# Layer norm, multi-head attention and top-2 mixture of experts, summed

A Trainium2 kernel in raw Bass, and a series of changes to it. Each change is traced through the code, then its result is given.

The kernel normalises 16 tiles of 128 rows, projects them on the tensor engine to queries, keys, values and gate logits, and picks two of eight experts per row. Rows are gathered by expert into 39 tiles, multiplied by expert weights that are split into high and low parts, stored to `y_dram`, and added by accumulating transfers onto the input rows in `acc`. Attention runs over four batches of eight units: score maxima enter the queries either through `max_rows` and `move_max` or directly, then come logits, exponentials, value sums and the output projection, whose tiles are added to the rows of `acc`, written to `res` and stored. The PSUM banks of `ps_r` and, at first, `ps_o` are handed out in the order of the list `ring`. Each engine runs its own program, and named counting semaphores such as `freed_by_act`, `misc_filled`, `max_moved`, `o_kept` and `last_made` are what orders them.

## The inputs

The reference program's inputs, by name, type and shape:

~~~text
L0_attn_x: float32 [4, 512, 512]
L0_attn_Wqk_w: float32 [128, 512]
L0_attn_Wqk_b: float32 [128]
L0_attn_Wv_w: float32 [64, 512]
L0_attn_Wv_b: float32 [64]
L0_attn_Wo_w: float32 [512, 64]
L0_attn_Wo_b: float32 [512]
L0_ffn_W_gate: float32 [512, 8]
L0_ffn_b_gate: float32 [8]
L0_ffn_W_e: float32 [8, 512, 512]
L0_ffn_b_e: float32 [8, 512]
~~~

## The kernel

This version passes the check below. Parts that the changes do not touch are left out, as marked.

~~~python
from contextlib import ExitStack
import concourse.bass as bass
from concourse import mybir
F32 = mybir.dt.float32
F32R = mybir.dt.float32r
BF16 = mybir.dt.bfloat16
F16 = mybir.dt.float16
I32 = mybir.dt.int32
U32 = mybir.dt.uint32
ALU = mybir.AluOpType
ACT = mybir.ActivationFunctionType
AX = mybir.AxisListType
P = 128
B, N, D = 4, 512, 512
T = B * N
NT = T // P
KC = D // P
H, HE = 8, 8
HD = H * HE
G = 2
HG = H // G
NE, F = 8, 512
QT = N // P
NS = (2 * T + NE * (P - 1)) // P
NSE = NS + NS % 2
NF = 8
NC = 2 * NT
EPS = 1e-5
BY_128 = 1.5 * 2.0 ** 30
VC = HE + 1
V0 = 2 * HD
GC = V0 + H * VC
PW = GC + NE
RI = 6
RW = 5
RING = 3
GROUPS = ((0, 2), (2, 4), (4, 6), (6, 8), (8, 12), (12, 16))
RX = 14
XF = 12
LATE = 4
NW = 2 * LATE
SCALES_AT = {0: 4, 2: 5}
SPLIT_STEP = dict(zip((5, 7, 9, 11, 13, 15), range(NW - 2)))
W_STEP = {0: 0, 1: 1, 3: 2, 5: 3, 7: 4, 9: 5, 11: 6, 12: 7}
LATE_STEP = {13: (LATE,), 14: (LATE + 1,), 15: (LATE + 2, LATE + 3)}
TOPS_AT = {8: (0,), **{i: (2 * i - 17, 2 * i - 16) for i in range(9, NT)}}
AFTER = NE - 1
K_LAY, Q_LAY = (0, 1, 1, 1), (0, 2, 0, 2)
FREE_0, FREE_1 = NT, 2 * NT
SCORES_AT = 5, 21
FIRST_UNIT_AT = NS - 2
assert SCORES_AT[0] + H * QT // 2 <= SCORES_AT[1] and SCORES_AT[1] + H * QT // 2 <= FIRST_UNIT_AT
TURNED_AT = {(0, 1): ("max", 1, 1), (0, 5): ("k", 3, 0), (0, 7): ("q", 3, 0), (1, 0): ("max", 2, 0), (1, 1): ("k", 3, 1), (1, 4): ("q", 3, 1), (1, 7): ("max", 2, 1), (2, 7): ("max", 3, 0), (3, 3): ("max", 3, 1)}
OUT_AT = (("o", 1), ("turn", 3), ("out", 5), ("out", 5), ("out", 7), ("out", 7))
LAST_OUT_AT = (("o", 2), ("turn", 3), ("out", 4), ("out", 4), ("out", 6), ("out", 7))
TURNS_AT = {18: ("k", 1), 20: ("q", 1), 32: ("k", 2), 34: ("q", 2)}
SCORES_IN = (0, 0, 2, 2, 2, 2, 1, 2, 1, 2, 1, 0, 1, 1, 2, 1, 2, 0, 2, 0, 1, 2, 0, 2, 1, 1, 1, 1, 2, 0, 1, 1, 1, 2, 2, 0, 2, 1, 2, 2, 2, 1, 1, 1, 0, 2, 0, 2, 1, 2, 1, 2, 0, 0, 0, 0, 0, 0, 0, 0, 0, 0, 0, 0)
FREE_AT = {e: (2 * T + (e + 1) * (P - 1)) // P for e in (3, 4, 5)}
BY_ROWS = [(b, g) for b in range(B - 1) for g in range(G)]
def attention_and_experts(nc, x, wqk, bqk, wv, bv, wo, bo, wg, bg, we, be, out):
    x_rows = x.rearrange("b n d -> (b n) d")
    out_rows = out.rearrange("b n d -> (b n) d")
    xn_dram = nc.dram_tensor("xn_rows", (T, D), F32).ap()
    y_dram = nc.dram_tensor("expert_rows", (NS * P, F), F32).ap()
    ctx = ExitStack()
    with ctx:
        def sb(name, shape, dt, where=ctx):
            return where.enter_context(nc.sbuf_tensor(name, shape, dt))
        def sem(name):
            return ctx.enter_context(nc.semaphore(name))
        ident = sb("ident", [P, P], F32)
# ... lines 72 to 162 left out
        ps_l = ctx.enter_context(nc.psum_tensor("ps_l", [P, 4, 512], F32))
        ps_r = ctx.enter_context(nc.psum_tensor("ps_r", [P, RING, 512], F32))
        ps_o = ctx.enter_context(nc.psum_tensor("ps_o", [P, 512], F32))
# ... lines 166 to 240 left out
        def first_values(b):
            return v_first[:, b - 1] if b else v_first_0[:]
        def second_values(b):
            return v_second[:, QT * (b - 1):QT * b] if b else v_second_0[:]
# ... lines 245 to 254 left out
        def tile_jobs(n):
            if n in TURNS_AT:
                kind, b = TURNS_AT[n]
                return [(kind, b, g) for g in range(G)]
            return {14: [("max", 0, 0)], 22: [("max", 0, 1)], 30: [("max", 1, 0)],
                    FIRST_UNIT_AT: [("first", 0, j) for j in range(HG)]}.get(n, [])
        def batch_scores(b, first, count):
            return [("score", b, HG * (a // (HG * QT)) + a % HG, a // HG % QT) for a in range(first, first + count)]
        def tile_scores(n):
            for b in range(2):
                k = n - SCORES_AT[b]
                if 0 <= k < H * QT // 2 and k % 2 == 0:
                    return batch_scores(b, 2 * k, HG)
            return []
        def tile_maxima(n):
            for b in range(2):
                k = n - SCORES_AT[b]
                if 0 <= k < H * QT // 2:
                    return batch_scores(b, 2 * k, 2)
            return []
        def spread_scores():
            halves = [[] for t in range(2 * 2 * HG * B)]
            left = [("score", b, g * HG + j, i) for b in range(2, B) for g in range(G) for i in range(QT) for j in range(HG)]
            for t, count in enumerate(SCORES_IN):
                for _ in range(count):
                    taken = [item[2] % HG for item in halves[t]] + [2 * (t % 2), 2 * (t % 2) + 1]
                    item = [item for item in left if item[2] % HG not in taken][0]
                    left.remove(item)
                    halves[t].append(item)
            return halves
        half_scores = spread_scores()
        TAIL = ("o", 0), ("o", 1), ("turn", 0), ("out", 0), ("turn", 1), ("out", 1), ("out", 2), ("out", 3), ("out", 4)
        LAST = 2 * HG * B - 1
        query_halves = [slice(N // 2 * part, N // 2 * (part + 1)) for part in range(2)]
        ring = [("k", 0, 0), ("k", 0, 1), ("q", 0, 0), ("q", 0, 1)]
        for n in range(NS):
            ring += tile_scores(n) + tile_jobs(n)
        for b in range(B):
            for u in range(2 * HG):
                t = 2 * (2 * HG * b + u)
                ring += half_scores[t] + unit_jobs(b, u) + half_scores[t + 1]
        in_tiles = 4 + sum(len(tile_scores(n) + tile_jobs(n)) for n in range(NS))
        last_jobs = [job for u in range(HG, 2 * HG) for job in unit_jobs(B - 1, u)]
        in_bank = {item: n % (RING + 1) if n < in_tiles else (n - in_tiles) % RING for n, item in enumerate(ring)}
        in_bank |= {job: n % (RING - 1) for n, job in enumerate(last_jobs)}
        user_before = {item: [other for other in ring[:n] if in_bank[other] == in_bank[item]][-1:] for n, item in enumerate(ring)}
        KEPT = ("k", "q", "max", "turn", "first")
# ... lines 302 to 306 left out
        def ring_bank(item):
            return ps_r[:, in_bank[item], :] if in_bank[item] < RING else ps_o[:]
        def wait_kept(eng, item):
            if item[0] in KEPT:
                eng.wait_ge(freed_by_act, act_no[item] + 1)
            else:
                eng.wait_ge(freed_by_dve, dve_no[item] + 1)
        def wait_bank(eng, item):
            for other in user_before[item]:
                wait_kept(eng, other)
        def wait_moved(eng, b, g):
            eng.wait_ge(max_moved, 16 * 2 * QT * (G * b + g + 1))
        def wait_filled(eng, job):
            eng.wait_ge(misc_filled, misc_no[job] + 1)
        def wait_tail(eng, kind, part):
            eng.wait_ge(misc_filled, len(misc_no) + TAIL.index((kind, part)) + 1)
        first_half_2 = ps_r[:, in_bank[ring[0]], 0:D // 2]
        def logit_pair(half):
            return (ps_t, ps_y)[half]
        def last_sums(part):
            return (ps_o[:], ps_r[:, RING - 1, :])[part]
        def tail_bank(i):
            return (ps_l[:, 2, :], ps_r[:, 2, :], ps_o[:], ps_l[:, 3, :], ps_r[:, 0, :])[i]
        def v_columns(ap):
            return ap[:, :, V0:GC].rearrange("p c (h e) -> p c h e", e=VC)
        ramp_ps, lower_ps = ps_t[:, 0, 0:NSE], ps_t[:, 0, NE * NE:2 * NE * NE].rearrange("p (e f) -> p e f", e=NE)
        pairs_ps, tokens_ps = ps_t[:, 0, P:2 * P], ps_t[:, 0, 3 * P + 2 * NC:3 * P + 3 * NC]
        ramp_pairs = pairs_ps.bitcast(F16).rearrange("p (c k) -> p c k", k=2)
        token_pairs = tokens_ps[:, 0:NC // 2].bitcast(F16).rearrange("p (j k) -> p j k", k=2)
        place = ps_t[:, 0, 2 * P:2 * P + NT * NE].rearrange("p (i e) -> p i e", e=NE)
        slot_f = ps_t[:, 0, 3 * P:3 * P + NC].rearrange("p (r i) -> p r i", r=2)
        assert NSE <= NE * NE and 2 * NE * NE <= P and NT * NE <= P and T <= 2 ** 11 and (NT - 2) % 2 == 0
        slot_t = ps_t[:, 0, 3 * P + NC:3 * P + 2 * NC].rearrange("p (r i) -> p r i", r=2)
        wp_ps = ps_r[:, 0:2, :].rearrange("p a (c n) -> p (a c) n", c=2)[:, :, 0:3 * HD]
        def x_buf(i):
            at = i % RX
            if at < RI:
                return row_in[:, at, :]
            return w_split[:, NE - 1, (at - RI) // KC, (at - RI) % KC, :].bitcast(F32)
        def x_landed(eng, i):
            eng.wait_ge(x_in[i % RX], 16 * (i // RX + 1))
# ... lines 348 to 354 left out
        def by_columns(w):
            return w[:].rearrange("k (p c) -> k c p", c=KC)
        def weight_buf(n):
            return w_split[:, NE - 2, 0, n, :].bitcast(F32)
        def norm_group(i):
            return [first <= i < end for first, end in GROUPS].index(True)
        def lay_out(eng, step, steps, b, which):
            s, first, hi_at, lo_at, laid = ((0, 0.0, (2, 10), 18, q_laid[b]) if which == "q" else
                                            (1, 1.0, (2, 18), 10, k_laid[b]))
            exact = proj[:, QT * b:QT * (b + 1), 0:2 * HD].rearrange("p i (h e s) -> p i h e s", e=HE, s=2)[:, :, :, :, s]
            heads = lay[(Q_LAY if which == "q" else K_LAY)[b]][:].rearrange("p i (h c) -> p i h c", c=32)
            for at in hi_at:
                eng.tensor_copy(heads[:, :, :, at:at + HE].bitcast(F32R), exact).then_inc(step, 1)
            eng.memset(heads[:, :, :, 0:2], first).then_inc(step, 1)
            steps[0] += 3
            eng.wait_ge(step, steps[0])
            eng.tensor_tensor(heads[:, :, :, lo_at:lo_at + HE], exact, heads[:, :, :, hi_at[0]:hi_at[0] + HE],
                              ALU.subtract).then_inc(laid, 1)
        block = ctx.enter_context(nc.Block())
        @block.sync
        def _(sp):
            def load_x(i):
                if i >= RX:
                    sp.wait_ge(xn_made, i - RX + 1)
                sp.dma_start(x_buf(i), x_rows[i * P:(i + 1) * P, :]).then_inc(x_in[i % RX], 16)
            def load_w(c):
                if c >= RW:
                    sp.wait_ge(w_hi_made, c - RW + 1)
                e, half = divmod(c, 2)
                src = we[e].rearrange("(c p) h -> p c h", p=P)[:, 2 * half:2 * half + 2, :]
                sp.dma_start(w_split[:, e, 1, 2 * half:2 * half + 2, :].bitcast(F32), src).then_inc(w_in[c % RW], 16)
            def load_late(e):
                if e == NE - 1:
                    sp.wait_ge(xn_made, RX)
                sp.dma_start(w_split[:, e, 1, :, :].bitcast(F32), we[e].rearrange("(c p) h -> p c h", p=P)).then_inc(late_in[e - LATE], 16)
            for i in range(XF):
                load_x(i)
            for i in range(NT):
                sp.wait_ge(xn_made, i + 1)
                sp.dma_start(xn_dram[i * P:(i + 1) * P, :], row_mid[:, i % 4, :]).then_inc(xn_out[i % 4], 16)
                if i + XF < NT:
                    load_x(i + XF)
# ... lines 397 to 400 left out
            def load_bias_e(k):
                es = slice(NE // 2 * k, NE // 2 * (k + 1))
                sp.dma_start(bias_e[:, es, :], be[es, :].rearrange("(a e) h -> a e h", a=1).to_broadcast([P, NE // 2, F])).then_inc(bias_e_in[k], 16)
            sp.wait_ge(projected, NT)
            sp.wait_ge(proj_kept, NT)
            load_bias_e(0)
            sp.wait_ge(rows_turned, 2)
            load_bias_e(1)
            def move_max(b, g):
                if (b, g) != (0, 0):
                    sp.wait_ge(max_moved, 16 * 2 * QT * (G * b + g))
                wait_kept(sp, ("max", b, g))
                for s in range(2):
                    for i in range(QT):
                        rows = slice((s * QT + i) * HG, (s * QT + i + 1) * HG)
                        sp.dma_start(q_t[b][s:P:32, g, i * P:(i + 1) * P].bitcast(F32), max_rows[rows, g, :].bitcast(F32)).then_inc(max_moved, 16)
            def load_acc(i):
                sp.dma_start(acc[:, i, :], x_rows[i * P:(i + 1) * P, :]).then_inc(acc_in[i], 16)
            MOVES_AT = {15: (0, 0), 23: (0, 1), 31: (1, 0)}
            ACC_AT = {FREE_AT[3] - 1: range(0, 7), FREE_AT[4] - 1: range(7, 15), FREE_AT[5] - 1: range(15, NT)}
            for n in range(NS):
                sp.wait_ge(y_done, n + 1)
                sp.dma_start(y_dram[n * P:(n + 1) * P, :], row_mid[:, n % 4, :]).then_inc(y_out[n % 4], 16)
                if n in MOVES_AT:
                    move_max(*MOVES_AT[n])
                for i in ACC_AT.get(n, ()):
                    load_acc(i)
            def store(i):
                if i < NT - QT:
                    wait_kept(sp, ("out", i // QT, i % QT))
                elif i < NT - 1:
                    sp.wait_ge(res_made, i - (NT - QT) + 1)
                else:
                    for part in range(2):
                        sp.wait_ge(last_made, part + 1)
                        cs = query_halves[part]
                        sp.dma_start(out_rows[i * P:(i + 1) * P, cs], res[:, i % 4, cs]).then_inc(res_out[i % 4], 16)
                    return
                sp.dma_start(out_rows[i * P:(i + 1) * P, :], res[:, i % 4, :]).then_inc(res_out[i % 4], 16)
            move_max(1, 1)
            move_max(2, 0)
            for i in range(NT):
                if i == 2:
                    move_max(2, 1)
                store(i)
            for s in range(4):
                sp.wait_ge(res_out[s], 16 * (NT // 4 + (s == (NT - 1) % 4)))
        @block.gpsimd
        def _(pool):
            steps = [0]
            def link(ins):
                steps[0] += 1
                ins.then_inc(pool_step, 1)
                pool.wait_ge(pool_step, steps[0])
            link(pool.memset(ident[:], 0.0))
            pool.affine_select(out=ident[:], in_=ident[:], compare_op=ALU.not_equal, fill=1.0, base=0,
                               pattern=[[-1, P]], channel_multiplier=1).then_inc(consts_ready, 1)
            pool.memset(eps_t[:], EPS).then_inc(consts_ready, 1)
            link(pool.memset(ones[:], 1.0))
# ... lines 460 to 467 left out
            def root(g):
                ts = slice(*GROUPS[g])
                pool.wait_ge(var_ready, g + 1)
                link(pool.tensor_scalar(small[:, 0, ts], mv[:, ts, 1], EPS, None, ALU.add))
                pool.tensor_tensor(small[:, 2, ts], small[:, 0, ts], small[:, 4, ts], ALU.pow).then_inc(root_ready, 1)
            def pool_scales(g):
                ts = slice(*GROUPS[g])
                mean, d, r, a, s = mv[:, ts, 0], small[:, 0, ts], small[:, 2, ts], small[:, 1, ts], small[:, 3, ts]
                pool.wait_ge(var_ready, g + 1)
                link(pool.tensor_scalar(d, mv[:, ts, 1], EPS, None, ALU.add))
                link(pool.tensor_tensor(r, d, small[:, 4, ts], ALU.pow))
                link(pool.tensor_tensor(a, r, d, ALU.mult))
                link(pool.tensor_tensor(d, a, r, ALU.mult))
                link(pool.tensor_scalar(a, d, 0.5, -1.5, ALU.mult, ALU.add))
                link(pool.tensor_tensor(s, a, r, ALU.mult))
                pool.tensor_tensor(small[:, 6, ts], mean, s, ALU.mult).then_inc(norm_ready, 1)
                pool.tensor_scalar(small[:, 5, ts], s, -1.0, None, ALU.mult).then_inc(norm_ready, 1)
            def low_half(c):
                e, half = divmod(c, 2)
                pool.wait_ge(w_in[c % RW], 16 * (c // RW + 1))
                pool.wait_ge(w_hi_made, c + 1)
                cs = slice(2 * half, 2 * half + 2)
                pool.tensor_tensor(w_split[:, e, 1, cs, :], w_split[:, e, 1, cs, :].bitcast(F32), w_split[:, e, 0, cs, :].bitcast(F32),
                                   ALU.subtract).then_inc(w_lo_made, 1)
# ... lines 492 to 494 left out
            pool.memset(one_row, 1.0).then_inc(sums_ready, 1)
            link(pool.memset(small[:, 4, :], -0.5))
            root(0)
            root(1)
            pool_scales(2)
            pool_scales(3)
            pool.wait_ge(wo_in, 16)
            pool.tensor_copy(weight_buf(2).rearrange("p (c r k) -> p c r k", c=KC, r=2),
                             weight_buf(3)[:, 0:KC * HD].rearrange("p (c k) -> p c k", c=KC).unsqueeze(2).to_broadcast([P, KC, 2, HD])).then_inc(wo_doubled, 1)
            pool.wait_ge(consts_ready, 6)
            pool.tensor_copy(ramp_2[:], ramp[:].unsqueeze(2).to_broadcast([P, P, 2])).then_inc(pairs_ready, 1)
            pool.tensor_copy(token_2[:], token_i[:]).then_inc(pairs_ready, 1)
            for c in range(NW - 1):
                if c in SCALES_AT:
                    pool_scales(SCALES_AT[c])
                low_half(c)
            pool.wait_ge(projected, NT)
            pool.wait_ge(proj_kept, NT)
            pool.wait_ge(ramp_ready, 4)
            link(pool.memset(lay_0[:], 0.0))
            lay_out(pool, pool_step, steps, 0, "k")
            low_half(NW - 1)
            wait_filled(pool, ("k", 0, 1))
            lay_out(pool, pool_step, steps, 0, "q")
            for s in range(4):
                pool.wait_ge(xn_out[s], 16 * NT // 4)
            pool.wait_ge(xn_made, NT)
            pool.wait_ge(gather_ready, 1)
            def gather(n):
                if n >= RI:
                    pool.wait_ge(rows_turned, n - RI + 1)
                pool.indirect_dma_start(row_in[:, n % RI, :], None, xn_dram,
                                        bass.IndirectOffsetOnAxis(ap=gather_i[:, n:n + 1], axis=0)).then_inc(rows_in[n % RI], 16)
            for n in range(RI):
                if n == 3:
                    pool.wait_ge(experts_known, 1)
                    pool.wait_ge(gather_ready, 2)
                gather(n)
            pool.wait_ge(half_bias, 1)
            def widen(b):
                tiles = slice(QT * b, QT * (b + 1))
                heads = proj[:, tiles, V0:GC].rearrange("p i (g j e) -> p i g j e", g=G, e=VC)
                pool.tensor_copy(first_values(b)[:, :, 0:VC], heads[:, 0, 0]).then_inc(values_wide, 1)
                pool.tensor_copy(second_values(b)[:, :, :, VC:2 * VC], heads[:, :, 1]).then_inc(values_wide, 1)
            for n in range(NS):
                if n == 10:
                    pool.memset(v_first_0[:, :, VC:2 * VC], 0.0).then_inc(values_wide, 1)
                    pool.memset(v_second_0[:, :, :, 0:VC], 0.0).then_inc(values_wide, 1)
                    widen(0)
# ... lines 544 to 547 left out
                if n == FREE_0 - 1:
                    pool.wait_ge(y_made, FREE_0)
                    link(pool.memset(lay_1[:], 0.0))
                    lay_out(pool, pool_step, steps, 1, "k")
# ... lines 552 to 564 left out
            lay_out(pool, pool_step, steps, 3, "q")
            pool.wait_ge(y_made, NS)
            pool.memset(v_first[:, :, :, VC:2 * VC], 0.0).then_inc(values_wide, 1)
            pool.memset(v_second[:, :, :, 0:VC], 0.0).then_inc(values_wide, 1)
            widen(1)
            for s in range(4):
                pool.wait_ge(y_out[s], 16 * ((NS - s + 3) // 4))
            def add_rows(i, r):
                if r == 0:
                    pool.wait_ge(acc_in[i], 16)
                else:
                    pool.wait_ge(y_added[i], 16)
                pool.indirect_dma_start(acc[:, i, :], None, y_dram,
                                        bass.IndirectOffsetOnAxis(ap=slots_i[:, r, i:i + 1], axis=0),
                                        compute_op=ALU.add).then_inc(y_added[i], 16)
# ... lines 580 to 587 left out
        def _(act):
            def row(ap):
                return ap.rearrange("(a d) -> a d", a=1).to_broadcast([P, ap.shape[0]])
# ... lines 591 to 595 left out
            def one(ap):
                return ap.rearrange("(a d) -> a d", a=1)
# ... lines 598 to 601 left out
            def split_w(c):
                e, half = divmod(c, 2)
                if c < NW:
                    act.wait_ge(w_in[c % RW], 16 * (c // RW + 1))
                else:
                    act.wait_ge(late_in[e - LATE], 16)
                act.activation(w_split[:, e, 0, 2 * half:2 * half + 2, :], w_split[:, e, 1, 2 * half:2 * half + 2, :].bitcast(F32),
                               ACT.Copy).then_inc(w_hi_made, 1)
            def hi(i):
                act.wait_ge(turned, i + 1)
                if i >= 2:
                    act.wait_ge(projected, i - 1)
                act.activation(t_hi[:, i % 2, :], ps_t[:, i % 2, :], ACT.Copy).then_inc(hi_made, 1)
            def projection_halves():
                act.wait_ge(weights_turned, 1)
                act.activation(wp_hi[:, :, 0:V0], wp_ps[:, :, 0:V0], ACT.Copy).then_inc(weights_split, 1)
                act.activation(v_columns(wp_hi[:])[:, :, :, 0:HE], wp_ps[:, :, V0:3 * HD].rearrange("p c (h e) -> p c h e", e=HE),
                               ACT.Copy).then_inc(weights_split, 1)
            for i in range(NT):
                act.wait_ge(norm_ready, 2 * (norm_group(i) + 1))
# ... lines 622 to 629 left out
                if i == 1:
                    act.wait_ge(gate_turned, 1)
                    act.activation(wp_hi[:, :, GC:PW], gate_t, ACT.Copy).then_inc(weights_split, 1)
                if i >= 1:
                    hi(i - 1)
                if i == 1:
                    act.wait_ge(bias_spread, 1)
                    act.activation(bias_p[:], bias_ps, ACT.Copy).then_inc(bias_kept, 1)
                if i == 2:
                    act.dma_start(bias_o[:], row(bo)).then_inc(bias_o_in, 16)
# ... lines 640 to 644 left out
            act.wait_ge(pairs_ready, 2)
            act.activation(ramp_ps, ramp[:, 0:NSE], ACT.Copy).then_inc(ramp_ready, 1)
            act.activation(pairs_ps, ramp_2[:].rearrange("p c k -> p (c k)").bitcast(F32), ACT.Copy).then_inc(ramp_ready, 1)
            act.activation(tokens_ps[:, 0:NC // 2], token_2[:].rearrange("p r i -> p (r i)").bitcast(F32), ACT.Copy).then_inc(ramp_ready, 1)
            act.activation(lower_ps, lower[:], ACT.Copy).then_inc(ramp_ready, 1)
            for c in range(NW - 2, NW):
                split_w(c)
            act.wait_ge(bias_o_in, 16)
            act.activation(bias_o[:], bias_o[:], ACT.Copy, scale=0.5).then_inc(half_bias, 1)
            act.wait_ge(wo_turned, 1)
            act.activation(by_columns(wo_hi), wo_ps, ACT.Copy).then_inc(wo_split, 1)
            for c in range(NW, NW + 4):
                split_w(c)
            def rows_high(n):
                if n == 0:
                    act.wait_ge(half_turned, 1)
                    act.activation(t_hi[:, 0, 0:D // 2], ps_t[:, 0, 0:D // 2], ACT.Copy).then_inc(half_hi, 1)
                    act.wait_ge(rows_turned, 1)
                    act.activation(t_hi[:, 0, D // 2:D], first_half_2, ACT.Copy).then_inc(rows_hi, 1)
                    return
                act.wait_ge(rows_turned, n + 1)
                if n >= 2:
                    act.wait_ge(y_made, n - 1)
                act.activation(t_hi[:, n % 2, :], ps_t[:, n % 2, :], ACT.Copy).then_inc(rows_hi, 1)
            def relu(n):
                act.wait_ge(y_biased, n + 1)
                act.activation(row_mid[:, n % 4, :], row_mid[:, n % 4, :], ACT.Relu, scale=0.5).then_inc(y_relu, 1)
            def keep(kind, b, g):
                job = (kind, b, g)
                wait_filled(act, job)
                if kind == "first":
                    act.wait_ge(y_made, FREE_1)
                    act.activation(probs[:, 0, g, :], ring_bank(job), ACT.Exp).then_inc(freed_by_act, 1)
                    return
                if kind == "k":
                    if b == 2:
                        act.wait_ge(y_made, FREE_1)
                    dst = k_t[b][:, g, :]
                elif kind == "q" or kind == "max" and (b, g) not in BY_ROWS:
                    dst = q_t[b][:, g, :]
                elif kind == "max":
                    if b >= 1:
                        wait_moved(act, b - 1, g)
                    act.activation(max_rows[:, g, :], ring_bank(job)[0:2 * QT * HG, 0:P], ACT.Copy).then_inc(freed_by_act, 1)
                    return
                else:
                    if b >= 1:
                        wait_filled(act, ("out", b - 1, QT - 1))
                    dst = o_t[:]
                act.activation(dst, ring_bank(job), ACT.Copy).then_inc(freed_by_act, 1)
            def exponentials(n, half):
                act.wait_ge(logits_ready, 2 * n + half - 1)
                if n == 1:
                    act.wait_ge(y_made, NS)
                if half == 0 and n >= 2:
                    act.wait_ge(pv_done, n - 1)
                for cs in query_halves if (n, half) == (LAST, 1) else [slice(0, N)]:
                    act.activation(probs[:, n % 2, 2 * half:2 * half + 2, cs], logit_pair(half)[:, :, cs], ACT.Exp).then_inc(exp_done, 1)
            for job in ring[0:4]:
                keep(*job)
# ... lines 705 to 719 left out
            def keep_o(units):
                act.wait_ge(pv_done, units)
                b = (units - 1) // (2 * HG)
                if b >= 1:
                    wait_filled(act, ("o", b - 1, 0))
                act.activation(o_sum[:, 0, :], ps_o[:], ACT.Copy).then_inc(o_kept, 1)
            for b in range(B):
                for u in range(2 * HG):
# ... lines 728 to 733 left out
                                if job[0] in KEPT:
                                    keep(*job)
                    if (u == 0 and b >= 1) or (b, u) == (B - 1, HG):
                        keep_o(n)
            for part in range(2):
                act.wait_ge(pv_done, LAST + 1 + part)
                act.activation(o_sum[:, 1, query_halves[part]], last_sums(part)[:, query_halves[part]], ACT.Copy).then_inc(o_kept, 1)
            wait_filled(act, ("out", B - 2, QT - 1))
            for part in range(2):
                wait_tail(act, "turn", part)
                act.activation(o_t[:, query_halves[part]], ps_y[:, part, query_halves[part]], ACT.Copy).then_inc(o_kept, 1)
            act.wait_ge(res_out[(NT - 1) % 4], 16 * ((NT - 1) // 4))
            for part in range(2):
                cs = query_halves[part]
                wait_tail(act, "out", QT - 1 + part)
                act.activation(res[:, (NT - 1) % 4, cs], tail_bank(QT - 1 + part)[:, cs], ACT.Copy).then_inc(last_made, 1)
        @block.vector
        def _(dve):
            steps = [0]
            def link(ins):
                steps[0] += 1
                ins.then_inc(dve_step, 1)
                dve.wait_ge(dve_step, steps[0])
            def moments(i):
                x_landed(dve, i)
                link(dve.bn_stats(stats[:, i % 4, :], x_buf(i)))
                dve.bn_aggr(mv[:, i, :], stats[:, i % 4, :]).then_inc(dve_step, 1)
                steps[0] += 1
            def variance(g):
                ts = slice(*GROUPS[g])
                dve.wait_ge(dve_step, steps[0])
                dve.tensor_scalar(ps_o[:, ts], mv[:, ts, 1], EPS, None, ALU.add).then_inc(var_ready, 1)
            ENDS = {end - 1 for first, end in GROUPS[2:]}
            def later_moments(i):
                x_landed(dve, i)
                link(dve.bn_stats(stats[:, i % 4, :], x_buf(i)))
                dve.bn_aggr(mv[:, i, :], stats[:, i % 4, :]).then_inc(var_ready if i in ENDS else dve_step, 1)
                steps[0] += i not in ENDS
# ... lines 772 to 783 left out
            def low(i):
                dve.wait_ge(hi_made, i + 1)
                if i >= 2:
                    dve.wait_ge(projected, i - 1)
                dve.tensor_tensor(t_lo[:, i % 2, :], ps_t[:, i % 2, :], t_hi[:, i % 2, :].bitcast(F32),
                                  ALU.subtract).then_inc(lo_made, 1)
            def keep_proj(i):
                dve.wait_ge(projected, i + 1)
                if i == 0:
                    dve.wait_ge(bias_kept, 1)
                dve.tensor_tensor(proj[:, i, :], ps_y[:, i % 2, 0:PW], bias_p[:], ALU.add).then_inc(proj_kept, 1)
            def top(i):
                dve.wait_ge(proj_kept, i + 1)
                logits = proj[:, i, GC:PW]
                link(dve.max(top_v[:, i, :], logits))
                dve.max_index(top_i[:, i, :], top_v[:, i, :], logits).then_inc(dve_step, 1)
                steps[0] += 1
# ... lines 801 to 828 left out
            def choose(first, end, chosen):
                ts = slice(first, end)
                dve.wait_ge(dve_step, steps[0])
                link(dve.tensor_copy(top_f[:, :, ts], top_i[:, ts, 0:2].rearrange("p i r -> p r i")))
                link(dve.tensor_tensor(pick[:, :, ts], ramp[:, 0:NE].unsqueeze(1).unsqueeze(1).to_broadcast([P, 2, end - first, NE]),
                                       top_f[:, :, ts].unsqueeze(3).to_broadcast([P, 2, end - first, NE]), ALU.is_equal))
                dve.tensor_reduce(chosen, pick[:, :, ts].rearrange("p r i e -> p i e r"), AX.X, ALU.max).then_inc(mask_ready, 1)
            dve.wait_ge(consts_ready, 6)
            dve.memset(mask[:, NT - 1:NT + 1, :], 0.0).then_inc(mask_ready, 1)
# ... lines 838 to 855 left out
            def tiles_hot(hot, first, end):
                return dve.tensor_tensor(hot[:], ramp_pairs[:, first:end, :].unsqueeze(1).to_broadcast([P, NC // 2, end - first, 2]),
                                         tiles.unsqueeze(2).to_broadcast([P, NC // 2, end - first, 2]), ALU.is_equal)
            def tokens_hot(val, hot, count):
                return dve.tensor_tensor(val[:], hot[:], token_pairs.unsqueeze(2).to_broadcast([P, NC // 2, count, 2]), ALU.mult)
# ... lines 861 to 881 left out
            def late_low(c):
                e, half = divmod(c, 2)
                dve.wait_ge(late_in[e - LATE], 16)
                dve.wait_ge(w_hi_made, c + 1)
                cs = slice(2 * half, 2 * half + 2)
                dve.tensor_tensor(w_split[:, e, 1, cs, :], w_split[:, e, 1, cs, :].bitcast(F32), w_split[:, e, 0, cs, :].bitcast(F32),
                                  ALU.subtract).then_inc(w_lo_made, 1)
# ... lines 889 to 906 left out
            def maximum(item):
                kind, b, h, i = item
                dve.wait_ge(scores_ready, score_no[item] + 1)
                if b >= 2 and item == group_scores[b, 0][0]:
                    dve.wait_ge(max_laid, 2 * (b - 1))
                dve.tensor_reduce(row_max[:, b % 2, h, i:i + 1], ring_bank(item), AX.X, ALU.max).then_inc(freed_by_dve, 1)
# ... lines 913 to 979 left out
            def result(b, i):
                n = QT * b + i
                job = ("out", b, i)
                dve.wait_ge(y_added[n], 32)
                if n >= 4:
                    dve.wait_ge(res_out[n % 4], 16 * (n // 4))
                wait_filled(dve, job)
                dve.tensor_tensor(res[:, n % 4, :], ring_bank(job), acc[:, n, :], ALU.add).then_inc(freed_by_dve, 1)
# ... lines 988 to 1026 left out
        def _(pe):
            def unread_ones(count):
                for _ in range(count):
                    pe.matmul(ps_r[:, 2, :], ones[:], ones[:].unsqueeze(1).to_broadcast([P, KC, P]), start=True, stop=True)
# ... lines 1031 to 1045 left out
            def turn(i):
                pe.wait_ge(xn_made, i + 1)
                if i >= 2:
                    pe.wait_ge(lo_made, i - 1)
                for c in range(KC):
                    mm = pe.transpose(ps_t[:, i % 2, c * P:(c + 1) * P], row_mid[:, i % 4, c * P:(c + 1) * P], ident[:])
                mm.then_inc(turned, 1)
# ... lines 1053 to 1074 left out
            def fill(kind, b, g):
# ... lines 1076 to 1091 left out
                elif kind == "o":
                    pe.wait_ge(o_kept, b + 1)
                    for i in range(QT):
                        mm = pe.transpose(bank[:, i * P:(i + 1) * P], o_sum[:, 0, i * P:(i + 1) * P], ident[:])
# ... lines 1096 to 1099 left out
                else:
                    wait_kept(pe, ("turn", b, 0))
                    ts = slice(g * P, (g + 1) * P)
                    pe.matmul(bank, o_t[:, ts], wo_hi[:], start=True, stop=False)
                    mm = pe.matmul(bank, o_t[:, ts], wo_lo[:], start=False, stop=True)
                mm.then_inc(misc_filled, 1)
            def scores(item):
                kind, b, h, i = item
                g, rows = h // HG, slice(32 * (h % HG), 32 * (h % HG) + 32)
                if item == group_scores[b, g][0]:
                    wait_kept(pe, ("k", b, g))
                    wait_kept(pe, ("q", b, g))
                wait_bank(pe, item)
                pe.matmul(ring_bank(item), q_t[b][rows, g, i * P:(i + 1) * P], k_t[b][rows, g, :], start=True, stop=True).then_inc(scores_ready, 1)
            def first_logits(job):
                rows = slice(32 * job[2], 32 * job[2] + 32)
                wait_moved(pe, 0, 0)
                wait_bank(pe, job)
                pe.matmul(ring_bank(job), k_t[0][rows, 0, 0:P], q_t[0][rows, 0, :], start=True, stop=True).then_inc(misc_filled, 1)
            def logits(b, u, half):
                g, kt = divmod(u, QT)
# ... lines 1121 to 1123 left out
                elif half == 1:
                    pe.wait_ge(y_biased, NS)
                else:
                    pe.wait_ge(rows_lo, NS)
                if kt == 0 and half == 0:
                    if (b, g) in BY_ROWS:
                        wait_moved(pe, b, g)
                    else:
                        wait_kept(pe, ("max", b, g))
                for k in range(2):
                    j = 2 * half + k
# ... lines 1135 to 1137 left out
            def values(b, u):
# ... lines 1139 to 1146 left out
                elif u == 0 or (b, u) == (B - 1, HG):
                    pe.wait_ge(o_kept, b + u // HG)
                both = b < B - 1
                if u == 0 and both:
# ... lines 1151 to 1160 left out
                            values_of = second_values(b)[:, kt, j, :]
                        elif both and kt == 0:
                            values_of = first_values(b)[:, j, :]
                        rows = slice(32 * j, 32 * j + (2 * VC if both and (g == 1 or kt == 0) else VC))
                        mm = pe.matmul(last_sums(part)[rows, cs], values_of, probs[:, n % 2, j, cs],
                                       start=(u == 0 if both else kt == 0), stop=(u == 2 * HG - 1 if both else kt == QT - 1))
                    if n == LAST or cs.stop == N:
                        mm.then_inc(pv_done, 1)
            def last_rows(part):
                pe.wait_ge(y_added[NT - 1], 32)
                pe.wait_ge(exp_done, 2 * LAST - 1)
                cs = query_halves[part]
                pe.matmul(tail_bank(QT - 1 + part)[:, cs], ident[:], acc[:, NT - 1, cs], start=True, stop=False)
            def unread(count, columns=D, bank=ps_r[:, 2, :]):
                for _ in range(count):
                    pe.matmul(bank[:, 0:columns], ones[:], ones[:].unsqueeze(1).to_broadcast([P, columns // P, P]), start=True, stop=True)
            pe.wait_ge(wo_doubled, 1)
            pe.wait_ge(lo_made, NT)
            for c in range(KC):
                mm = pe.transpose(ps_t[:, 1, c * P:(c + 1) * P], weight_buf(2)[:, c * P:(c + 1) * P], ident[:])
            mm.then_inc(wo_turned, 1)
            pe.wait_ge(mask_ready, 2)
            counts = ps_y[:, 0, 0:(NT + 1) * NE].rearrange("p (i e) -> p i e", e=NE)
            last = NT - 1
            pe.matmul(counts[:, :, :], before[:], mask[:, :, :], start=True, stop=False)
# ... lines 1186 to 1230 left out
            for n in range(NS):
# ... lines 1232 to 1247 left out
                for c in range(KC):
# ... lines 1249 to 1253 left out
                    for a, w in ((t_hi, 0), (t_hi, 1), (t_lo, 0)):
                        rhs = w_split[:, 0:last + 1, w, c, :][:, bass.ds(e, 1), :].rearrange("p a h -> p (a h)")
                        mm = pe.matmul(ps_y[:, n % 2, :], a[:, n % 2, ks], rhs, start=(k == 0), stop=(k == 3 * KC - 1))
                        k += 1
                mm.then_inc(y_made, 1)
                for item in tile_scores(n):
                    scores(item)
# ... lines 1261 to 1286 left out
            for kind, part in TAIL:
                if kind == "o":
                    pe.wait_ge(o_kept, B + 1 + part)
                    pe.wait_ge(freed_by_act, len(act_no))
                    pe.wait_ge(freed_by_dve, len(dve_no))
                    for i in range(QT // 2 * part, QT // 2 * (part + 1)):
                        mm = pe.transpose(ps_r[:, part, i * P:(i + 1) * P], o_sum[:, 1, i * P:(i + 1) * P], ident[:])
                    if part == 1:
                        mm.then_inc(misc_filled, 1)
                        last_rows(0)
                        continue
                elif kind == "turn":
                    pe.wait_ge(o_laid, B + 1 + part)
                    for i in range(QT // 2 * part, QT // 2 * (part + 1)):
                        mm = pe.transpose(ps_y[:, part, i * P:(i + 1) * P], o_tok[:, i, :], ident[:])
                    if part == 0:
                        mm.then_inc(misc_filled, 1)
                        last_rows(1)
                        continue
                elif part >= QT - 1:
                    cs = query_halves[part - QT + 1]
                    pe.wait_ge(o_kept, B + 4)
                    pe.matmul(tail_bank(part)[:, cs], o_t[:, N - P:N], wo_hi[:, cs], start=False, stop=False)
                    mm = pe.matmul(tail_bank(part)[:, cs], o_t[:, N - P:N], wo_lo[:, cs], start=False, stop=True)
                else:
                    pe.wait_ge(o_kept, B + 3 + part // 2)
                    ts = slice(part * P, (part + 1) * P)
                    pe.matmul(tail_bank(part), o_t[:, ts], wo_hi[:], start=True, stop=False)
                    mm = pe.matmul(tail_bank(part), o_t[:, ts], wo_lo[:], start=False, stop=True)
                mm.then_inc(misc_filled, 1)
_INS = ['L0_attn_x', 'L0_attn_Wqk_w', 'L0_attn_Wqk_b', 'L0_attn_Wv_w', 'L0_attn_Wv_b', 'L0_attn_Wo_w', 'L0_attn_Wo_b',
        'L0_ffn_W_gate', 'L0_ffn_b_gate', 'L0_ffn_W_e', 'L0_ffn_b_e']
_OUTS = [((B, N, D), 'float32')]
def kernel(**inputs):
    import numpy as _np
    import concourse.bacc as _bacc
    from concourse import mybir as _mybir
    from concourse.bass_utils import run_bass_kernel_spmd as _run
    nc = _bacc.Bacc("TRN2", target_bir_lowering=False, num_devices=1)
    arrays, args = {}, []
    for name in _INS:
        a = _np.ascontiguousarray(inputs[name])
        arrays[f"in_{name}_dram"] = a
        args.append(nc.dram_tensor(f"in_{name}_dram", a.shape, _mybir.dt.from_np(a.dtype), kind="ExternalInput").ap())
    for i, (shape, dtype) in enumerate(_OUTS):
        dt = _mybir.dt.from_np(_np.dtype(dtype))
        args.append(nc.dram_tensor(f"out_{i}_dram", shape, dt, kind="ExternalOutput").ap())
# ... lines 1334 to 1337 left out
~~~

## The check

Each version is built for the chip and then run in the instruction-level simulator with its race detector on. The run must end, and the outputs must be finite and agree with the reference within bounds. A version can fail by a data race (a PSUM bank conflict among them), a semaphore race, a deadlock, NaN or inf, wrong values, a read of memory that it has not written, or a refusal by the build. The simulator fills memory that was never written with NaN and refuses most reads of bytes that still belong to an earlier tile.

## Change 1, to the kernel above

~~~diff
--- before.py
+++ after.py
@@ -50,13 +50,13 @@
 SCORES_AT = 5, 21
 FIRST_UNIT_AT = NS - 2
 assert SCORES_AT[0] + H * QT // 2 <= SCORES_AT[1] and SCORES_AT[1] + H * QT // 2 <= FIRST_UNIT_AT
-TURNED_AT = {(0, 1): ("max", 1, 1), (0, 5): ("k", 3, 0), (0, 7): ("q", 3, 0), (1, 0): ("max", 2, 0), (1, 1): ("k", 3, 1), (1, 4): ("q", 3, 1), (1, 7): ("max", 2, 1), (2, 7): ("max", 3, 0), (3, 3): ("max", 3, 1)}
+TURNED_AT = {(0, 1): ("max", 1, 1), (0, 5): ("k", 3, 0), (0, 7): ("q", 3, 0), (1, 0): ("max", 2, 0), (1, 1): ("k", 3, 1), (1, 4): ("q", 3, 1), (2, 1): ("max", 2, 1), (2, 7): ("max", 3, 0), (3, 3): ("max", 3, 1)}
 OUT_AT = (("o", 1), ("turn", 3), ("out", 5), ("out", 5), ("out", 7), ("out", 7))
 LAST_OUT_AT = (("o", 2), ("turn", 3), ("out", 4), ("out", 4), ("out", 6), ("out", 7))
 TURNS_AT = {18: ("k", 1), 20: ("q", 1), 32: ("k", 2), 34: ("q", 2)}
 SCORES_IN = (0, 0, 2, 2, 2, 2, 1, 2, 1, 2, 1, 0, 1, 1, 2, 1, 2, 0, 2, 0, 1, 2, 0, 2, 1, 1, 1, 1, 2, 0, 1, 1, 1, 2, 2, 0, 2, 1, 2, 2, 2, 1, 1, 1, 0, 2, 0, 2, 1, 2, 1, 2, 0, 0, 0, 0, 0, 0, 0, 0, 0, 0, 0, 0)
 FREE_AT = {e: (2 * T + (e + 1) * (P - 1)) // P for e in (3, 4, 5)}
-BY_ROWS = [(b, g) for b in range(B - 1) for g in range(G)]
+BY_ROWS = [(b, g) for b in range(B - 1) for g in range(G) if (b, g) != (2, 1)]
 def attention_and_experts(nc, x, wqk, bqk, wv, bv, wo, bo, wg, bg, we, be, out):
     x_rows = x.rearrange("b n d -> (b n) d")
     out_rows = out.rearrange("b n d -> (b n) d")
@@ -414,37 +414,35 @@
                     for i in range(QT):
                         rows = slice((s * QT + i) * HG, (s * QT + i + 1) * HG)
                         sp.dma_start(q_t[b][s:P:32, g, i * P:(i + 1) * P].bitcast(F32), max_rows[rows, g, :].bitcast(F32)).then_inc(max_moved, 16)
-            def load_acc(i):
-                sp.dma_start(acc[:, i, :], x_rows[i * P:(i + 1) * P, :]).then_inc(acc_in[i], 16)
             MOVES_AT = {15: (0, 0), 23: (0, 1), 31: (1, 0)}
-            ACC_AT = {FREE_AT[3] - 1: range(0, 7), FREE_AT[4] - 1: range(7, 15), FREE_AT[5] - 1: range(15, NT)}
             for n in range(NS):
                 sp.wait_ge(y_done, n + 1)
                 sp.dma_start(y_dram[n * P:(n + 1) * P, :], row_mid[:, n % 4, :]).then_inc(y_out[n % 4], 16)
                 if n in MOVES_AT:
                     move_max(*MOVES_AT[n])
-                for i in ACC_AT.get(n, ()):
-                    load_acc(i)
+            def load_acc(i):
+                sp.dma_start(acc[:, i, :], x_rows[i * P:(i + 1) * P, :]).then_inc(acc_in[i], 16)
             def store(i):
                 if i < NT - QT:
                     wait_kept(sp, ("out", i // QT, i % QT))
                 elif i < NT - 1:
                     sp.wait_ge(res_made, i - (NT - QT) + 1)
                 else:
-                    for part in range(2):
-                        sp.wait_ge(last_made, part + 1)
-                        cs = query_halves[part]
-                        sp.dma_start(out_rows[i * P:(i + 1) * P, cs], res[:, i % 4, cs]).then_inc(res_out[i % 4], 16)
-                    return
+                    sp.wait_ge(last_made, 1)
                 sp.dma_start(out_rows[i * P:(i + 1) * P, :], res[:, i % 4, :]).then_inc(res_out[i % 4], 16)
+            sp.wait_ge(y_made, NS)
+            for i in range(QT):
+                load_acc(i)
             move_max(1, 1)
+            for i in range(QT, NT):
+                load_acc(i)
             move_max(2, 0)
             for i in range(NT):
-                if i == 2:
+                if i == QT:
                     move_max(2, 1)
                 store(i)
             for s in range(4):
-                sp.wait_ge(res_out[s], 16 * (NT // 4 + (s == (NT - 1) % 4)))
+                sp.wait_ge(res_out[s], 16 * NT // 4)
         @block.gpsimd
         def _(pool):
             steps = [0]
~~~

The change turns `("max", 2, 1)` at unit (2, 1) and takes it out of `BY_ROWS`, issues every `load_acc` after the expert loop, moves `move_max(2, 1)` to `i == QT`, and stores the last tile whole. Two things are to be checked: whether `q_t[2]` group 1 holds only its own queries and maxima when `logits` reads it, and whether `last_made` at 1 covers all columns of `res` stored.

`keep` sends a "max" job outside `BY_ROWS` to `dst = q_t[b][:, g, :]`. ACT therefore copies the bank of `("max", 2, 1)` over group 1 of `q_t[2]` and leaves `max_rows[:, 1, :]` with batch 1's maxima. The same test in `logits` makes PE use `wait_kept(pe, ("max", b, g))` at unit (2, 4), where `g` becomes 1.

SP still calls `move_max(2, 1)` at `i == QT`. Its `wait_kept(sp, ("max", b, g))` is released by the same ACT increment that releases PE. It then issues 2 * 4 = 8 transfers from `max_rows` into rows `s:P:32` of `q_t[2]` group 1. They raise only `max_moved`, and PE no longer waits on that count for this group. The logit matmuls can read those rows while the transfers write another batch's maxima into them.

`last_made` at 1 is a second fault: ACT raises it once per 256-column half, and the store reads 512 columns. It is met later, because PE runs `TAIL` after every batch's logits.

Verdict: it fails with a data race.

Result: the version failed with a data race.

~~~text
RaceCondition: Single-core race (core 0)
READ(q_t2) without proper synchronization with prior op WRITE(q_t2) that updates max_moved to 656, but this READ only waited on max_moved >= 640. The prior op is SDMA packets on HWDGE queue of SP (qSPDynamicHW) engines 0,1,2,3 (#145 on engine 0).
Prior Instruction I-277 :  SP DMACopy wait:S[freed_by_act]>=27 out=[dt.float32@q_t2_set+512:[[32768, 4], [1, 128]]] in=[dt.float32@max_rows_set+128:[[256, 4], [1, 128]]] queue=qSPDynamicHW mode=Copy oob_is_err=True cce_op=AluOpType.bypass single_packet=False ant_dge_precooked=False  update:S[max_moved]+=16
[cut]
~~~

## Change 2, to the kernel above

~~~diff
--- before.py
+++ after.py
@@ -50,7 +50,7 @@
 SCORES_AT = 5, 21
 FIRST_UNIT_AT = NS - 2
 assert SCORES_AT[0] + H * QT // 2 <= SCORES_AT[1] and SCORES_AT[1] + H * QT // 2 <= FIRST_UNIT_AT
-TURNED_AT = {(0, 1): ("max", 1, 1), (0, 5): ("k", 3, 0), (0, 7): ("q", 3, 0), (1, 0): ("max", 2, 0), (1, 1): ("k", 3, 1), (1, 4): ("q", 3, 1), (1, 7): ("max", 2, 1), (2, 7): ("max", 3, 0), (3, 3): ("max", 3, 1)}
+TURNED_AT = {(0, 1): ("max", 1, 1), (0, 5): ("k", 3, 0), (0, 7): ("q", 3, 0), (1, 0): ("max", 2, 0), (1, 1): ("k", 3, 1), (1, 4): ("q", 3, 1), (2, 0): ("max", 2, 1), (2, 7): ("max", 3, 0), (3, 3): ("max", 3, 1)}
 OUT_AT = (("o", 1), ("turn", 3), ("out", 5), ("out", 5), ("out", 7), ("out", 7))
 LAST_OUT_AT = (("o", 2), ("turn", 3), ("out", 4), ("out", 4), ("out", 6), ("out", 7))
 TURNS_AT = {18: ("k", 1), 20: ("q", 1), 32: ("k", 2), 34: ("q", 2)}
~~~

The change moves the job `("max", 2, 1)` in `TURNED_AT` from unit (1, 7) to unit (2, 0). Two things are to be checked: whether `move_max(2, 1)` can land in `q_t[2]` before the `wait_moved` that guards that group's `logits`, and whether `fill` and `keep` of this job at unit (2, 0) form no circular wait with `keep_o` and `values`.

`wait_moved(pe, 2, 1)` asks `max_moved` for 16 * 2 * 4 * 6 = 768. `BY_ROWS` has six pairs and each move issues eight transfers of 16, so 768 is the full sum, reached only when all 48 have landed. SP gets to `move_max(2, 1)` after `store(0)` and `store(1)`, whose jobs `OUT_AT` puts at unit 5 of batch 1, and then waits for the job kept at (2, 0). `g, kt = divmod(u, QT)` first gives group 1 at unit (2, 4), four units on. Before `keep` rewrites `max_rows[:, 1, :]`, `wait_moved(act, b - 1, g)` asks for 512.

At `u == 0` ACT keeps the unit's jobs before `keep_o(n)`, and `values(2, 0)` waits for `o_kept` at 2. PE must therefore fill before it runs `values`. One loop body serves all batches, and the passing kernel already turns `("max", 2, 0)` at (1, 0) under the same two waits, so it has that order. `keep_o(16)` needs `pv_done` at 16 and `("o", 0, 0)`, both from batch 1. No wait points forward.

Verdict: it passes the check.

Result: the version passed the check.

## Change 3, on top of change 2

~~~diff
--- before.py
+++ after.py
@@ -414,37 +414,35 @@
                     for i in range(QT):
                         rows = slice((s * QT + i) * HG, (s * QT + i + 1) * HG)
                         sp.dma_start(q_t[b][s:P:32, g, i * P:(i + 1) * P].bitcast(F32), max_rows[rows, g, :].bitcast(F32)).then_inc(max_moved, 16)
-            def load_acc(i):
-                sp.dma_start(acc[:, i, :], x_rows[i * P:(i + 1) * P, :]).then_inc(acc_in[i], 16)
             MOVES_AT = {15: (0, 0), 23: (0, 1), 31: (1, 0)}
-            ACC_AT = {FREE_AT[3] - 1: range(0, 7), FREE_AT[4] - 1: range(7, 15), FREE_AT[5] - 1: range(15, NT)}
             for n in range(NS):
                 sp.wait_ge(y_done, n + 1)
                 sp.dma_start(y_dram[n * P:(n + 1) * P, :], row_mid[:, n % 4, :]).then_inc(y_out[n % 4], 16)
                 if n in MOVES_AT:
                     move_max(*MOVES_AT[n])
-                for i in ACC_AT.get(n, ()):
-                    load_acc(i)
+            def load_acc(i):
+                sp.dma_start(acc[:, i, :], x_rows[i * P:(i + 1) * P, :]).then_inc(acc_in[i], 16)
             def store(i):
                 if i < NT - QT:
                     wait_kept(sp, ("out", i // QT, i % QT))
                 elif i < NT - 1:
                     sp.wait_ge(res_made, i - (NT - QT) + 1)
                 else:
-                    for part in range(2):
-                        sp.wait_ge(last_made, part + 1)
-                        cs = query_halves[part]
-                        sp.dma_start(out_rows[i * P:(i + 1) * P, cs], res[:, i % 4, cs]).then_inc(res_out[i % 4], 16)
-                    return
+                    sp.wait_ge(last_made, 1)
                 sp.dma_start(out_rows[i * P:(i + 1) * P, :], res[:, i % 4, :]).then_inc(res_out[i % 4], 16)
+            sp.wait_ge(y_made, NS)
+            for i in range(QT):
+                load_acc(i)
             move_max(1, 1)
+            for i in range(QT, NT):
+                load_acc(i)
             move_max(2, 0)
             for i in range(NT):
-                if i == 2:
+                if i == QT:
                     move_max(2, 1)
                 store(i)
             for s in range(4):
-                sp.wait_ge(res_out[s], 16 * (NT // 4 + (s == (NT - 1) % 4)))
+                sp.wait_ge(res_out[s], 16 * NT // 4)
         @block.gpsimd
         def _(pool):
             steps = [0]
~~~

The change issues all `load_acc` transfers after the expert loop behind `y_made`, moves `move_max(2, 1)` from `i == 2` to `i == QT`, and stores the last tile with one transfer. Two things are to be checked: whether the bytes of `acc` have no reader left once `y_made` reaches `NS`, and whether `last_made` at 1 means that every column of the last `res` tile is written.

`FREE_AT` is 35, 36 and 37 for experts 3, 4 and 5, so the version it starts from issued the `acc` loads after `y_done` 35, 36 and 37. Now SP has passed `y_done` at 39 and also `y_made` at `NS` = 39 before the first load. Each load sits behind every wait it had, and its consumer `add_rows` still waits for `acc_in[i]`. `move_max(1, 1)`, ahead of the last twelve loads, waits for a job at unit (0, 1), which needs no `acc` tile. The first place holds.

ACT writes the last tile in a loop `for part in range(2)`: columns 0:256 of `res[:, 3, :]`, then columns 256:512, each with `.then_inc(last_made, 1)`. The second activation also waits for `("out", 4)`, a later PE group. `store(15)` now runs `sp.wait_ge(last_made, 1)` and reads all 512 columns. The count is 1 after the first half alone, while two increments mark the full tile. Nothing orders the transfer's read of columns 256:512 after the second write.

Verdict: it fails with a data race.

Result: the version failed with a data race.

~~~text
RaceCondition: Single-core race (core 0)
READ(res) without proper synchronization with prior op WRITE(res) which is Activation instruction #250, but this READ is only synchronized with Activation instructions through #249. The current op is SDMA packets on HWDGE queue of SP (qSPDynamicHW) engines 0,1,2,3,4,5,6,7,8,9,10,11,12,13,14,15 (#164 on engine 0).
Prior Instruction I-1499 : ACT Activation wait:S[misc_filled]>=56 out=[dt.float32@res_set+1792:[[2048, 128], [1, 256]]] in=[dt.float32@ps_r_set+256:[[1536, 128], [1, 256]], 0, 1, 0] func=ActivationFunctionType.Copy  update:S[last_made]++1
[cut]
~~~

## Change 4, on top of change 2

~~~diff
--- before.py
+++ after.py
@@ -283,7 +283,7 @@
                     halves[t].append(item)
             return halves
         half_scores = spread_scores()
-        TAIL = ("o", 0), ("o", 1), ("turn", 0), ("out", 0), ("turn", 1), ("out", 1), ("out", 2), ("out", 3), ("out", 4)
+        TAIL = ("o", 0), ("o", 1), ("turn", 0), ("out", 0), ("turn", 1), ("out", 1), ("out", 2), ("out", 3)
         LAST = 2 * HG * B - 1
         query_halves = [slice(N // 2 * part, N // 2 * (part + 1)) for part in range(2)]
         ring = [("k", 0, 0), ("k", 0, 1), ("q", 0, 0), ("q", 0, 1)]
@@ -326,7 +326,7 @@
         def last_sums(part):
             return (ps_o[:], ps_r[:, RING - 1, :])[part]
         def tail_bank(i):
-            return (ps_l[:, 2, :], ps_r[:, 2, :], ps_o[:], ps_l[:, 3, :], ps_r[:, 0, :])[i]
+            return (ps_l[:, 2, :], ps_r[:, 2, :], ps_o[:], ps_l[:, 3, :])[i]
         def v_columns(ap):
             return ap[:, :, V0:GC].rearrange("p c (h e) -> p c h e", e=VC)
         ramp_ps, lower_ps = ps_t[:, 0, 0:NSE], ps_t[:, 0, NE * NE:2 * NE * NE].rearrange("p (e f) -> p e f", e=NE)
@@ -431,20 +431,16 @@
                 elif i < NT - 1:
                     sp.wait_ge(res_made, i - (NT - QT) + 1)
                 else:
-                    for part in range(2):
-                        sp.wait_ge(last_made, part + 1)
-                        cs = query_halves[part]
-                        sp.dma_start(out_rows[i * P:(i + 1) * P, cs], res[:, i % 4, cs]).then_inc(res_out[i % 4], 16)
-                    return
+                    sp.wait_ge(last_made, 1)
                 sp.dma_start(out_rows[i * P:(i + 1) * P, :], res[:, i % 4, :]).then_inc(res_out[i % 4], 16)
             move_max(1, 1)
             move_max(2, 0)
             for i in range(NT):
-                if i == 2:
+                if i == QT:
                     move_max(2, 1)
                 store(i)
             for s in range(4):
-                sp.wait_ge(res_out[s], 16 * (NT // 4 + (s == (NT - 1) % 4)))
+                sp.wait_ge(res_out[s], 16 * NT // 4)
         @block.gpsimd
         def _(pool):
             steps = [0]
@@ -743,10 +739,8 @@
                 wait_tail(act, "turn", part)
                 act.activation(o_t[:, query_halves[part]], ps_y[:, part, query_halves[part]], ACT.Copy).then_inc(o_kept, 1)
             act.wait_ge(res_out[(NT - 1) % 4], 16 * ((NT - 1) // 4))
-            for part in range(2):
-                cs = query_halves[part]
-                wait_tail(act, "out", QT - 1 + part)
-                act.activation(res[:, (NT - 1) % 4, cs], tail_bank(QT - 1 + part)[:, cs], ACT.Copy).then_inc(last_made, 1)
+            wait_tail(act, "out", QT - 1)
+            act.activation(res[:, (NT - 1) % 4, :], tail_bank(QT - 1), ACT.Copy).then_inc(last_made, 1)
         @block.vector
         def _(dve):
             steps = [0]
@@ -1170,7 +1164,7 @@
                 pe.wait_ge(y_added[NT - 1], 32)
                 pe.wait_ge(exp_done, 2 * LAST - 1)
                 cs = query_halves[part]
-                pe.matmul(tail_bank(QT - 1 + part)[:, cs], ident[:], acc[:, NT - 1, cs], start=True, stop=False)
+                pe.matmul(tail_bank(QT - 1)[:, cs], ident[:], acc[:, NT - 1, cs], start=(part == 0), stop=False)
             def unread(count, columns=D, bank=ps_r[:, 2, :]):
                 for _ in range(count):
                     pe.matmul(bank[:, 0:columns], ones[:], ones[:].unsqueeze(1).to_broadcast([P, columns // P, P]), start=True, stop=True)
@@ -1303,15 +1297,10 @@
                         mm.then_inc(misc_filled, 1)
                         last_rows(1)
                         continue
-                elif part >= QT - 1:
-                    cs = query_halves[part - QT + 1]
-                    pe.wait_ge(o_kept, B + 4)
-                    pe.matmul(tail_bank(part)[:, cs], o_t[:, N - P:N], wo_hi[:, cs], start=False, stop=False)
-                    mm = pe.matmul(tail_bank(part)[:, cs], o_t[:, N - P:N], wo_lo[:, cs], start=False, stop=True)
                 else:
                     pe.wait_ge(o_kept, B + 3 + part // 2)
                     ts = slice(part * P, (part + 1) * P)
-                    pe.matmul(tail_bank(part), o_t[:, ts], wo_hi[:], start=True, stop=False)
+                    pe.matmul(tail_bank(part), o_t[:, ts], wo_hi[:], start=(part < QT - 1), stop=False)
                     mm = pe.matmul(tail_bank(part), o_t[:, ts], wo_lo[:], start=False, stop=True)
                 mm.then_inc(misc_filled, 1)
 _INS = ['L0_attn_x', 'L0_attn_Wqk_w', 'L0_attn_Wqk_b', 'L0_attn_Wv_w', 'L0_attn_Wv_b', 'L0_attn_Wo_w', 'L0_attn_Wo_b',
~~~

The change gathers the last tile in one bank with one copy and one store, dropping `("out", 4)` from `TAIL`, and moves `move_max(2, 1)` to `i == QT`. Two things are to be checked: whether both `last_rows` halves survive in `tail_bank(QT - 1)` for the products to add to, and whether `move_max(2, 1)`, queued behind `store(3)`, is reached without a circular wait on `logits`.

`tail_bank(3)` is `ps_l[:, 3, :]`, one 2 KiB bank. `last_rows(0)` writes columns 0:256 with `start` true, `last_rows(1)` writes columns 256:512 with it false, and both `("out", 3)` products have it false. By the PSUM page of the Trainium skill, the first clears the written-bits of the whole bank, and an unflagged matmul overwrites where the bit is clear and adds where it is set. The second half thus overwrites, and the products add over all 512 columns. The version it starts from already held `last_rows(0)` in this bank across the same `TAIL` entries.

ACT waits for `("out", 3)`, the eighth of eight `TAIL` increments, copies all columns and raises `last_made` once, which the store waits for. Four stores per slot give 64 = `16 * NT // 4`.

`store(3)` waits for `("out", 0, 3)`, which `OUT_AT` puts at unit 7 of batch 1; `result(0, 3)` needs that job and `y_added[3]`. `move_max(2, 1)` then waits for the job at (2, 0), while the group's `logits` begin at (2, 4). No wait points forward.

Verdict: it passes the check.

Result: the version passed the check.

## Change 5, on top of change 4

~~~diff
--- before.py
+++ after.py
@@ -414,17 +414,14 @@
                     for i in range(QT):
                         rows = slice((s * QT + i) * HG, (s * QT + i + 1) * HG)
                         sp.dma_start(q_t[b][s:P:32, g, i * P:(i + 1) * P].bitcast(F32), max_rows[rows, g, :].bitcast(F32)).then_inc(max_moved, 16)
-            def load_acc(i):
-                sp.dma_start(acc[:, i, :], x_rows[i * P:(i + 1) * P, :]).then_inc(acc_in[i], 16)
             MOVES_AT = {15: (0, 0), 23: (0, 1), 31: (1, 0)}
-            ACC_AT = {FREE_AT[3] - 1: range(0, 7), FREE_AT[4] - 1: range(7, 15), FREE_AT[5] - 1: range(15, NT)}
             for n in range(NS):
                 sp.wait_ge(y_done, n + 1)
                 sp.dma_start(y_dram[n * P:(n + 1) * P, :], row_mid[:, n % 4, :]).then_inc(y_out[n % 4], 16)
                 if n in MOVES_AT:
                     move_max(*MOVES_AT[n])
-                for i in ACC_AT.get(n, ()):
-                    load_acc(i)
+            def load_acc(i):
+                sp.dma_start(acc[:, i, :], x_rows[i * P:(i + 1) * P, :]).then_inc(acc_in[i], 16)
             def store(i):
                 if i < NT - QT:
                     wait_kept(sp, ("out", i // QT, i % QT))
@@ -433,7 +430,12 @@
                 else:
                     sp.wait_ge(last_made, 1)
                 sp.dma_start(out_rows[i * P:(i + 1) * P, :], res[:, i % 4, :]).then_inc(res_out[i % 4], 16)
+            sp.wait_ge(y_made, NS)
+            for i in range(QT):
+                load_acc(i)
             move_max(1, 1)
+            for i in range(QT, NT):
+                load_acc(i)
             move_max(2, 0)
             for i in range(NT):
                 if i == QT:
~~~

The change takes the `load_acc` transfers out of the expert loop and issues them behind `y_made` at `NS`, four before `move_max(1, 1)` and the rest after it. Two things are to be checked: whether every earlier access to the bytes of `acc` has finished when the loads start, and whether the loads queued behind `move_max(1, 1)` reach `acc_in` without a circular wait through `add_rows` and `result`.

`FREE_AT` is 35, 36 and 37 for experts 3, 4 and 5, so the version it starts from issued the loads after `y_done` reached 35, 36 and 37. SP now leaves the loop with `y_done` at 39 and then waits for `y_made` at 39, raised by the last matmul of each of the 39 expert tiles. Every load therefore starts behind all the waits it had, and behind every expert product. The later users still follow the load: `add_rows` waits for `acc_in[i]`, and `result`, DVE's last loop over tiles 12 to 14 and `last_rows` wait for `y_added` at 32.

The first four loads need nothing more. The other twelve follow `move_max(1, 1)`, which waits for `max_moved` at 16 * 2 * 4 * 3 = 384 and for `("max", 1, 1)`. The three moves that make up 384 are issued inside the loop at 15, 23 and 31. `("max", 1, 1)` is turned at unit (0, 1), and its `keep` waits for 256. Batch 0's "out" jobs come at units 5 and 7 of batch 1, so no `result` stands before that job and the chain never returns to these loads.

Verdict: it passes the check.

Result: the version passed the check.
